# A change to a kernel

A Trainium2 kernel in raw Bass. Each change is traced through the code before it is run; then its result is given, and at the end why.

## The inputs

The reference program's inputs, by name, type and shape:

~~~text
x: float32 [6250, 256]
src: int32 [100000]
dst: int32 [100000]
edge_type_16: int32 [100000]
L0_gnn_relvectors: float32 [16, 256]
L0_gnn_w_ih: float32 [768, 256]
L0_gnn_w_hh: float32 [768, 256]
L0_gnn_b_ih: float32 [768]
L0_gnn_b_hh: float32 [768]
L0_ffn_sW1: float32 [256, 256]
L0_ffn_sb1: float32 [256]
L0_ffn_sW2: float32 [256, 128]
L0_ffn_sb2: float32 [128]
L0_ffn_sW3: float32 [128, 256]
L0_ffn_sb3: float32 [256]
L0_ffn_eW1: float32 [4, 256, 128]
L0_ffn_eb1: float32 [4, 128]
L0_ffn_eW2: float32 [4, 128, 64]
L0_ffn_eb2: float32 [4, 64]
L0_ffn_eW3: float32 [4, 64, 256]
L0_ffn_eb3: float32 [4, 256]
L0_ffn_gW: float32 [256, 4]
L0_ffn_gb: float32 [4]
L1_gnn_W: float32 [256, 256]
L1_gnn_b: float32 [256]
L1_ffn_Wr: float32 [256, 8]
L1_ffn_br: float32 [8]
L1_ffn_ln_g: float32 [8, 256]
L1_ffn_ln_b: float32 [8, 256]
L1_ffn_W1: float32 [8, 256, 1024]
L1_ffn_b1: float32 [8, 1024]
L1_ffn_W2: float32 [8, 1024, 256]
L1_ffn_b2: float32 [8, 256]
~~~

## The kernel

This version passes the check below. Parts that the changes do not touch are left out, as marked.

~~~python
from contextlib import ExitStack
import concourse.bass as bass
from concourse import mybir
F32 = mybir.dt.float32
F16 = mybir.dt.float16
FR = mybir.dt.float32r
I32 = mybir.dt.int32
ALU = mybir.AluOpType
ACT = mybir.ActivationFunctionType
AX = mybir.AxisListType.X
ds = bass.ds
P = 128
# ... lines 13 to 25 left out
CHUNKS = EP * EJ
U = 4
M = 8
MH = 8
LANDED = 4
BLOCKS = CHUNKS // U
PASS = -(-(BLOCKS + M) // M) * M
SPAN = 1024
KCOLS = (1 + PASS) * U
# ... lines 35 to 54 left out
def program(nc, a, out):
    assert NT == GROUPS * GW + 1 and EP * EJ * P >= NE and BLOCKS % LANDED == 0 and BLOCKS % 2 == 0 and M == MH and PASS % M == 0
    def narrow(value, low, high):
        return nc.s_assert_within(value, low, high, skip_runtime_bounds_check_because=LOOP)
    with ExitStack() as ctx:
        def sem(name):
            return ctx.enter_context(nc.semaphore(name))
# ... lines 62 to 64 left out
        free_after = nc.dram_tensor("free_after", (NT, PASS), I32).ap()
# ... lines 66 to 89 left out
        srcT = sb("srcT", [P, CHUNKS], I32, graph)
        windows = sb("windows", [1, 3 * NT], I32, graph)
        passes = sb("passes", [1, 1], I32, graph)
        frees = sb("frees", [1, PASS], I32, graph)
# ... lines 94 to 105 left out
        def settled(eng):
            eng.sem_inc(waits_passed, 1)
# ... lines 108 to 134 left out
        def ln_variance(dve, chain, var_ready, w, w0, stats_, mean_var_):
            settled(dve)
# ... lines 137 to 139 left out
            settled(dve)
# ... lines 141 to 163 left out
        def layer_buffers(n, where):
            return (sb(f"rows{n}", [P, M * U, (PITCH, ROW)[n]], F16, where),
                    sb(f"onehot{n}", [P, MH * U, P], F16, where), sb(f"spare{n}", [P, 1], F32, where),
# ... lines 167 to 212 left out
        upto, upto_i, base_i, free_i = (hot_words[:, k * PASS:(k + 1) * PASS] for k in range(4))
        upto_i, base_i, free_i = (v.bitcast(I32) for v in (upto_i, base_i, free_i))
        at_block = hot_words[:, 4 * PASS:6 * PASS].rearrange("p (k d) -> p k d", d=PASS)
# ... lines 216 to 256 left out
        with nc.Block() as block:
# ... lines 258 to 285 left out
            def _(pool):
# ... lines 287 to 291 left out
                nc.gpsimd.iota(upto_i[:, :], pattern=[[1, PASS]], base=0, channel_multiplier=0).then_inc(iotas, 1)
                nc.gpsimd.iota(base_i[:, :], pattern=[[1, PASS]], base=MH - M + 1, channel_multiplier=PASS).then_inc(iotas, 1)
# ... lines 294 to 373 left out
            def _(dve):
# ... lines 375 to 380 left out
                for edge in (slice(0, U), slice(U + CHUNKS, KCOLS)):
# ... lines 382 to 411 left out
                for n in range(3):
                    dst = (dstT, srcT, typeT)[n]
                    c0 = 0 if n == 1 else U
# ... lines 415 to 426 left out
                chain.link(nc.vector.tensor_single_scalar(coli[0:NT, 2:4], coli[0:NT, 0:2], U.bit_length() - 1,
# ... lines 428 to 454 left out
                chain.link(nc.vector.scalar_tensor_tensor(top, nth, float(PASS), last, ALU.mult, ALU.add))
                chain.link(nc.vector.tensor_scalar(top[:, 0:1], top[:, 0:1], 0.0, None, ALU.max))
                top = scan(top, first, ALU.max)
                chain.link(nc.vector.tensor_scalar(last, nth, float(PASS), 1.0, ALU.mult, ALU.subtract))
                chain.link(nc.vector.tensor_tensor(last, last, bump, ALU.mult))
                chain.link(nc.vector.tensor_tensor(top[:, 0:NT - 1], top[:, 0:NT - 1], last[:, 1:NT], ALU.max))
                chain.link(nc.vector.tensor_scalar(top[:, NT - 1:NT], nth[:, NT - 1:NT], float(PASS), float(BLOCKS - 1),
# ... lines 462 to 469 left out
                chain.link(nc.vector.tensor_scalar(last, nth, -float(PASS), 1.0, ALU.mult, ALU.add))
# ... lines 471 to 474 left out
                chain.link(nc.vector.scalar_tensor_tensor(bump[:, 1:NT], nth[:, 1:NT], -float(PASS), top[:, 0:NT - 1],
# ... lines 476 to 485 left out
                nc.vector.tensor_tensor(free_i[0:NT, :], bank[7][0:NT, 2 * P:2 * P + PASS], base_i[0:NT, :],
# ... lines 487 to 512 left out
                for c in range(C):
                    turned += 1
                    dve.wait_ge(raw_turned, turned)
                    nc.vector.tensor_scalar(gcnT[:, c, :], bank[(turned - 1) % 6][:, 0:D], 1.0 / SCALE, None,
                                            ALU.mult).then_inc(raw_copied, 1)
                chain.link(nc.vector.tensor_tensor(brz[:, :], bih[:, 0:4], bhh[:, 0:4], ALU.add))
                chain.end()
                variance_chain, rstd_chain = Chain(dve, "variance_chain", 1), Chain(dve, "rstd_chain", 1)
                dve.wait_ge(x_loaded, 16)
                dve.wait_ge(x_tail_loaded, 16)
                def stages(g, w, buffers):
                    stats_, mean_var_, stdev_, rstd_, h4_, part_ = buffers
                    def variance():
                        variance_chain.begin(g)
                        ln_variance(dve, variance_chain, s_var, w, g * GW, stats_, mean_var_)
                    def normalise():
                        rstd_chain.begin(g)
                        ln_rstd_(dve, rstd_chain, s_std, g, w, stdev_, rstd_)
                        nc.vector.tensor_copy(ln_mean[:, ds(g * GW, w)], mean_var_[:, 0:w, 0])
                        nc.vector.tensor_scalar(ln_rstd[:, ds(g * GW, w)], rstd_[:, 0:w], 1.0 / SCALE, None, ALU.mult)
                        dve.wait_ge(s_hi, TURN_CREDIT + 2 * g - 2)
                        ln_apply(g * GW, w, h4_, mean_var_, rstd_).then_inc(s_h, 1)
                    def first_rest():
                        dve.wait_ge(s_h, g + 1)
                        for half, lo, k in halves(w):
                            dve.wait_ge(s_hi, TURN_CREDIT + 2 * g + half + 1)
                            nc.vector.tensor_tensor(part_[:, lo:lo + k, D:2 * D], h4_[:, lo:lo + k, :],
                                                    part_[:, lo:lo + k, 0:D], ALU.subtract).then_inc(s_lo, 1)
                    return [variance, normalise, first_rest]
                table1_groups(dve, stages)
            @block.tensor
            def _(pe):
                pe.wait_ge(consts_ready, 7)
                for n in range(3):
                    pe.wait_ge(edges_float, n + 1)
                    for half in range(2):
                        j0, k = (0, 4) if half == 0 else (4, 3)
                        for j in range(k):
                            j_ = EJ - 1 - (j0 + j)
                            last = nc.tensor.matmul(bank[2 * n + half][:, j * EP:(j + 1) * EP],
                                                    edge_f[n][0:EP, j_ * P:(j_ + 1) * P], mirror[0:EP, :],
                                                    start=True, stop=True, skip_group_check=True)
                        last.then_inc(edges_turned, 1)
                pe.wait_ge(lohi_ready, 1)
                for n in range(2):
                    last = nc.tensor.transpose(bank[6][0:NT, n * EP:(n + 1) * EP], lohi[0:EP, n, :],
                                               ident[0:EP, 0:EP])
                last.then_inc(lohi_turned, 1)
                pe.wait_ge(col_ready, 1)
                for n in range(2):
                    last = nc.tensor.matmul(bank[7][0:1, n * NT:(n + 1) * NT], col[0:NT, 5 + n:6 + n], ident[0:NT, 0:NT],
                                            start=True, stop=True)
                last.then_inc(row_ready, 1)
                pe.wait_ge(col_ready, 2)
                for n, row in enumerate((3, 4)):
                    last = nc.tensor.matmul(bank[7][0:NT, 2 * NT + n:2 * NT + n + 1], tables[0:1, row, :], ones[0:1, 0:1],
                                            start=True, stop=True)
                last.then_inc(row_ready, 1)
                pe.wait_ge(col_ready, 3)
                for n in range(2):
                    last = nc.tensor.matmul(bank[7][0:NT, 2 * P:2 * P + PASS], on_pass[0:NT, n, :], at_block[0:NT, n, :],
                                            start=n == 0, stop=n == 1)
                last.then_inc(row_ready, 1)
                pe.wait_ge(loads_done, 16 * weights["loads"])
                pe.wait_ge(edges_copied, 6)
                turned = 0
                for n, blocks in enumerate((6, 6, 2)):
                    for c in range(C):
                        for j0 in range(0, blocks, 4):
                            k = min(4, blocks - j0)
                            if turned >= 6:
                                pe.wait_ge(raw_copied, turned - 5)
                            for j in range(k):
                                last = nc.tensor.transpose(bank[turned % 6][:, j * P:(j + 1) * P],
                                                           wraw[n][:, j0 + j, c * P:(c + 1) * P], ident[:, :])
                            last.then_inc(raw_turned, 1)
                            turned += 1
        setup.close()
        class Gather:
            def __init__(self, name, table, with_types):
                self.table, self.with_types = table, with_types
                self.pitch = PITCH if with_types else ROW
                self.landed = [sem(f"{name}_rows_landed{m}") for m in range(LANDED)]
                self.rows_ready = sem(name + "_rows_ready")
                self.frees = sem(name + "_frees")
                self.used = sem(name + "_used")
                self.hot = sem(name + "_onehot_ready")
                self.done = sem(name + "_window_done")
                self.evacuated = sem(name + "_window_evacuated")
        def window_first(eng, t):
            return eng.value_load(windows[0:1, ds(t, 1)], min_val=0, max_val=NT * PASS)
        def ring(eng, n, blocks):
            return narrow(eng.snap((n % blocks) * U), 0, (blocks - 1) * U)
        def pool_chunks(pool, q):
            count = pool.value_load(passes[0:1, 0:1], min_val=1, max_val=NT)
            with pool.Fori(0, count) as p:
                pool.dma_start(frees[:, :], free_after[ds(p, 1), :]).then_inc(q.frees, 16)
                pool.wait_ge(q.frees, p * 16 + 16)
                settled(pool)
                def ready(i, blocks):
                    pool.wait_ge(q.landed[i % LANDED],
                                 p * (BLOCKS // LANDED * 16 * U) + (i // LANDED + 1) * (16 * U))
                    pool.sem_inc(q.rows_ready, blocks)
# ... lines 616 to 625 stand in the diff
                            out=rows[:, k % (M * U), 0:ROW], out_offset=None, in_=q.table,
# ... lines 627 to 634 stand in the diff
                with dve.If(blocks > MH):
                    dve_onehots_of(dve, q, t, MH, blocks)
            else:
                dve_onehots_of(dve, q, t, 0, dve.value_load(early[0:1, ds(t, 1)], min_val=1, max_val=MH))
        def dve_onehots_of(dve, q, t, j0, j1):
            opening = window_first(dve, t)
            before = dve.snap(opening + t)
            first = narrow(dve.value_load(windows[0:1, ds(t + 2 * NT, 1)]), 0, PASS)
            base = tbase[:, ds(t, 1)]
            if q.with_types:
                types = rows[:, :, :].rearrange("p s (c r) -> p (s c) r", r=RELS)
            def block_onehots(j):
                n = dve.snap(before + j)
                k = narrow(dve.snap((first + j) * U), 0, KCOLS - U)
                slot = ring(dve, n, MH)
                dve.wait_ge(q.used, n + 1)
                last = nc.vector.scalar_tensor_tensor(
                    onehot[:, ds(slot, U), :], iota_row[:, :].unsqueeze(1).to_broadcast([P, U, P]), base,
                    dstT[:, ds(k, U)].unsqueeze(2).to_broadcast([P, U, P]), ALU.add, ALU.is_equal)
                if q.with_types:
                    first_use = 1 if j0 > 0 or isinstance(t, int) and t == 0 else (j + (MH - 1)) // MH
                    at = dve.snap(ring(dve, dve.snap(opening + j), M) * (PITCH // RELS) + (PITCH // RELS - 1) - first_use)
                    at = narrow(at, 0, ((M - 1) * U + 1) * (PITCH // RELS) - 1)
                    last = nc.vector.tensor_tensor(
                        types[:, ds(at, U, PITCH // RELS), :],
                        iota_row[:, 0:RELS].unsqueeze(1).to_broadcast([P, U, RELS]),
                        typeT[:, ds(k, U)].unsqueeze(2).to_broadcast([P, U, RELS]), ALU.is_equal)
                last.then_inc(q.hot, 1)
            with dve.Fori(j0, j1) as j:
                block_onehots(j)
        def pe_window(pe, q, t, acc):
            first = window_first(pe, t)
            blocks = pe.value_load(windows[0:1, ds(t + NT, 1)], min_val=1, max_val=PASS + 1)
            ring_rows, hots = (ring_[:, :, :].rearrange("p s d -> p (s d)") for ring_ in (rows, onehot))
            width = D + RELS if q.with_types else D
            nc.tensor.matmul(acc[:, 0:width], zlhs, zrhs[:, 0:width], start=True, stop=False, skip_group_check=True)
            with pe.Fori(0, blocks) as j:
                m = pe.snap(first + j)
                n = pe.snap(m + t)
                slot, hot_slot = ring(pe, m, M), ring(pe, n, MH)
                row0 = narrow(pe.snap(slot * q.pitch), 0, (M - 1) * U * q.pitch)
                hot0 = narrow(pe.snap(hot_slot * P), 0, (MH - 1) * U * P)
                pe.wait_ge(q.hot, n + 1)
                pe.wait_ge(q.rows_ready, m + 1)
                for s in range(U):
                    hot = hots[:, ds(hot0 + s * P, P)]
                    for at, cols in ((0, D), (D, width)):
                        last = nc.tensor.matmul(acc[:, 0:cols], hot, ring_rows[:, ds(row0 + (s * q.pitch + at), cols)],
                                                start=False, stop=False, skip_group_check=True)
                last.then_inc(q.used, 1)
            nc.tensor.matmul(acc[:, 0:RELS], zlhs, zrhs[:, 0:RELS], start=False, stop=True,
                             skip_group_check=True).then_inc(q.done, 1)
        def pe_windows(pe, q, g, i, banks):
            t = first_window(g) + i
            only = isinstance(g, int) and g == 0
            if q.with_types and i == GW - 1:
                pe.wait_ge(q.evacuated, first_window(g) + 1)
            if not q.with_types and not (isinstance(t, int) and t < GW):
                pe.wait_ge(q.evacuated, t + 1 - GW)
            if not q.with_types and only:
                i = GW - 1
            pe_window(pe, q, t, banks[i])
        def router_buffers(name, where):
            f = {k: sb(f"{name}_{k}", [P, GW, E1], F32, where) for k in ("lg", "ex", "p", "c", "eq1", "eq2", "p2")}
            f.update({k: sb(f"{name}_{k}", [P, GW], F32, where) for k in ("m", "m1", "m2", "i", "s", "w1", "w2", "e")})
            return f
        def router_logits(f, chain, logits, bias, w, experts):
            lg = f["lg"][:, 0:w, 0:experts]
            chain.link(nc.vector.tensor_tensor(lg, logits.rearrange("p (t e) -> p t e", e=experts),
                                               bias[:, :].unsqueeze(1).to_broadcast([P, w, experts]), ALU.add))
            chain.link(nc.vector.tensor_reduce(f["m"][:, 0:w], lg, AX, ALU.max))
            m = f["m"][:, 0:w].unsqueeze(2).to_broadcast([P, w, experts])
            return nc.vector.tensor_tensor(lg, lg, m, ALU.subtract)
        def router_choice(f, chain, w, experts):
            def wide(v):
                return v[:, 0:w].unsqueeze(2).to_broadcast([P, w, experts])
            ex, p, c, eq1, eq2, p2 = (f[k][:, 0:w, 0:experts] for k in ("ex", "p", "c", "eq1", "eq2", "p2"))
            index = ts_idx[:, 0:w, 0:experts]
            chain.link(nc.vector.tensor_reduce(f["s"][:, 0:w], ex, AX, ALU.add))
            chain.link(nc.vector.reciprocal(f["s"][:, 0:w], f["s"][:, 0:w]))
# ... lines 715 to 808 left out
        def turn(g, w, b0, b1, ready, done, pe):
            pe.wait_ge(S[ready], g + 1)
# ... lines 811 to 1428 left out
        def expert_ready(eng):
            def ready(b, e, pair):
                eng.wait_ge(X["weights_ready"], e * 2 + 2)
                eng.wait_ge(X["first_small_loaded"], 16 * SMALL)
                eng.wait_ge(X["small_loaded"], e * (16 * SMALL) + CREDIT)
            return ready
# ... lines 1435 to 1440 left out
        with nc.Block() as block:
            @block.sync
            def _(sp):
                sp.sem_inc(X["small_loaded"], CREDIT)
                load_raw(sp, 1)
                with sp.Fori(0, E1 // 2) as pair:
                    for b in range(2):
                        e = pair * 2 + b
                        sp.wait_ge(X["expert_done"], e + CREDIT)
                        settled(sp)
                        def next_small():
                            sp.wait_ge(X["weights_ready"], e * 2 + 4)
                            settled(sp)
# ... lines 1454 to 1458 left out
            def _(pool):
# ... lines 1460 to 1466 left out
                def shift_to(n, at):
                    shift.begin(n + 1)
                    pool.wait_ge(X["y_ready"], n * SUB + 1)
                    settled(pool)
                    for newer, older in ((to_mid[:, :], to_old), (to_new[:, :], to_mid), (to_list[:, at], to_new)):
                        shift.link(nc.gpsimd.tensor_copy(older[:, :], newer))
                        settled(pool)
                def load(n, at):
                    pool.wait_ge(X["xs_turned"], n + CREDIT)
                    settled(pool)
                    nc.gpsimd.tensor_copy(rows_of[:, :], from_list[:, at]).then_inc(X["rows_known"], 1)
                    pool.wait_ge(X["rows_known"], n + 1)
                    settled(pool)
                    for s in range(SUB):
                        nc.gpsimd.indirect_dma_start(
                            out=xs[:, s, :], out_offset=None, in_=normal,
                            in_offset=bass.IndirectOffsetOnAxis(rows_of[:, s:s + 1], axis=0)).then_inc(X["xs_loaded"], 16)
                def store(n):
                    for s in range(SUB):
                        pool.wait_ge(X["y_ready"], n * SUB + s + 1)
                        settled(pool)
                        nc.gpsimd.indirect_dma_start(
                            out=results, out_offset=bass.IndirectOffsetOnAxis(to_old[:, s:s + 1], axis=0),
                            in_=ys[:, s, :], in_offset=None).then_inc(X["y_out"], 16)
# ... lines 1491 to 1670 left out
~~~

## The check

Each version is built for the chip and then run in the instruction-level simulator with its race detector on. The run must end, and the outputs must be finite and agree with the reference within bounds. A version can fail by a data race, a semaphore race, a deadlock, NaN or inf, wrong values, a read of memory that it has not written, or a refusal by the build. The simulator fills memory that was never written with NaN and refuses most reads of bytes that still belong to an earlier tile.

## Change 1, to the kernel above

~~~diff
--- before.py
+++ after.py
@@ -616,10 +616,14 @@
                 def free(i):
                     pool.wait_ge(q.used, pool.value_load(frees[0:1, i:i + 1], min_val=1, max_val=NT * (PASS + 1) + MH))
                     settled(pool)
+                def paced(i):
+                    pool.wait_ge(q.landed[i % LANDED],
+                                 p * (BLOCKS // LANDED * 16 * U) + i // LANDED * (16 * U) + 16 * (U - 1))
+                    settled(pool)
                 free(0)
                 for i in range(BLOCKS):
                     for s in range(U):
-                        if i % 2 == 1 and s == U // 2:
+                        if i > 0 and s == (U // 2 if i % 2 == 1 else 1):
                             ready(i - 1, 1)
                         k = i * U + s
                         nc.gpsimd.indirect_dma_start(
@@ -627,8 +631,9 @@
                             in_offset=bass.IndirectOffsetOnAxis(srcT[:, k:k + 1], axis=0)).then_inc(q.landed[i % LANDED], 16)
                     if i + 1 < BLOCKS:
                         free(i + 1)
-                    if i % 2 == 1:
-                        ready(i, 1 if i < BLOCKS - 1 else 1 + PASS - BLOCKS)
+                    if i % 2 == 1 and i + 1 < BLOCKS:
+                        paced(i)
+                ready(BLOCKS - 1, 1 + PASS - BLOCKS)
         def dve_onehots(dve, q, t, late):
             if late:
                 blocks = dve.value_load(windows[0:1, ds(t + NT, 1)], min_val=1, max_val=PASS + 1)
~~~

### Trace

1. The diff, in order.
 - Hunk 1 adds `paced(i)`. It waits on `q.landed[i % LANDED]` at pass base + `i // LANDED * 64 + 48`, then calls `settled(pool)`.
 - Hunk 1 also widens the mid-block `ready(i - 1, 1)`: odd i still at s = 2, and now even i > 0 at s = 1.
 - Hunk 2 removes `ready(i, ...)` after each odd block, calls `paced(i)` there except on the last block, and puts `ready(BLOCKS - 1, 1 + PASS - BLOCKS)` after the loop.
 - No buffer, bank, shape or gather operand changes.

2. Publication of rows, first trips. Block 0: four gathers add 64 to landed[0], then `free(1)`. Block 1: two gathers, `ready(0)` waits landed[0] >= 64 and rows_ready becomes 1, two more gathers, `free(2)`, `paced(1)`. Block 2: one gather, `ready(1)` waits landed[1] >= 64 and rows_ready becomes 2. Block 3: two gathers, `ready(2)` waits landed[2] >= 64, rows_ready 3. Block 4: one gather, then `ready(3)` waits landed[3] >= 64. Every block is published once and in order.

3. Last trip. `BLOCKS % 2 == 0` makes BLOCKS - 1 odd, so `ready(BLOCKS - 2)` comes at s = 2 and the call after the loop publishes the last block with 1 + PASS - BLOCKS. The total is BLOCKS - 1 + 1 + PASS - BLOCKS = PASS, as before. The count expected by `pe.wait_ge(q.rows_ready, m + 1)` therefore stands.

4. Does the later `ready(i)` starve the PE while `free` waits? At `free(i + 1)` the old code had published blocks through i - 1: for odd i by the s = 2 call, for even i by the odd block's closing call. The new code has also published through i - 1 for both parities, the even case at s = 1. `free(0)` of the next pass comes after the final ready. No `free` sees fewer rows than before, so no new cycle forms with `q.used`.

5. Can `paced` hang? For i = 1 its bound is 48 and four issued gathers bring 64. For i = 5 it is 64 + 48 = 112, with 128 due. For i = 7 it is landed[3] >= 112, with 128 due. Pass p adds `p * (BLOCKS // LANDED * 64)`, exactly one pass's increments. The bound is always reached.

6. Does the PE read rows before they land? It goes by `rows_ready`, raised only after the full 64-step bound in `ready`. Block i + 4 shares the semaphore of block i, and its first gather follows `ready(i)`: block 4's gathers are issued after `ready(0)` in block 1. At each `ready`, then, only that block's four increments can bring the value to its bound, so all four are needed. Row data stays ordered. Slot reuse still passes `free`.

7. Outstanding gathers: the old code had at most six before a mid-block wait (block 0 plus two of block 1). The new code has one possibly unfinished gather after `paced`, plus one, then up to four of the even block plus two of the odd. Six again, so descriptor load does not grow.

8. What meets the bound in `paced(1)`? Four gathers of block 1 all carry `.then_inc(q.landed[i % LANDED], 16)` on landed[1]. At least the last two were issued after the previous `ready`, and none of the four has been waited for individually. The value goes 0 to 64 and the wait asks for 48. Gathers 0, 1, 2 may supply it; so may 0, 1, 3, or partial counts from all four.

9. Does queue order fix which three? The Trainium skill's page "DMA: Bandwidth & Descriptors" says that engines finish independently, that two DMAs in flight sharing one semaphore can fill each other's count, and that only the full increment proves landing. Issue on the Pool queue thus does not single out gathers 0 to 2. No wait or clear separates the fourth increment from this wait. `settled(pool)` follows the wait and adds to `waits_passed`; it does not order the increments.

10. Is the ambiguity harmless because no data hangs on `paced`? For values, yes, by step 6. A check on semaphores looks at the wait itself, though, and this wait can be met by different sets of unordered increments. The printed waits on `landed` in the passing code ask for a whole block's 64, and the semaphores rotate by LANDED so that a neighbouring block's increments cannot fill in. `paced` breaks that arrangement on its first execution.

11. Weighing: publication counts, slot reuse, liveness and row landing all close. The single remaining fault is the three-of-four wait in `paced`, present in each odd block except the last. Whether the detector orders same-queue gathers is not printed, which leaves some chance of a pass. The forecast is a semaphore race at `paced(1)`.

Verdict before the run: it fails with a semaphore race (chance of passing: 36 in 100).

### Result

The version failed with a semaphore race.

~~~text
SemaphoreRace: Pool (I-805) waits for semaphore $130 g1_rows_landed1 >= 48, which can be met by Pool (I-775) (incremented it to 16), Pool (I-778) (incremented it to 32), Pool (I-787) (incremented it to 48) and also by Pool (I-778) (incremented it to 32), Pool (I-787) (incremented it to 48), Pool (I-790) (incremented it to 64): on hardware the wait may pass after either.
~~~

## Trying a fix

Step 8 found it: `paced(1)` asks `g1_rows_landed1` for 48, which I-775, I-778, I-787 or I-778, I-787, I-790 can supply. A repair needs only whole-block waits; `ready(i)`, one gather later, already asks for all 64, so `paced` goes.

~~~diff
--- before.py
+++ after.py
@@ -617,8 +617,4 @@
                     pool.wait_ge(q.used, pool.value_load(frees[0:1, i:i + 1], min_val=1, max_val=NT * (PASS + 1) + MH))
                     settled(pool)
-                def paced(i):
-                    pool.wait_ge(q.landed[i % LANDED],
-                                 p * (BLOCKS // LANDED * 16 * U) + i // LANDED * (16 * U) + 16 * (U - 1))
-                    settled(pool)
                 free(0)
                 for i in range(BLOCKS):
@@ -632,6 +628,4 @@
                     if i + 1 < BLOCKS:
                         free(i + 1)
-                    if i % 2 == 1 and i + 1 < BLOCKS:
-                        paced(i)
                 ready(BLOCKS - 1, 1 + PASS - BLOCKS)
         def dve_onehots(dve, q, t, late):
~~~

Every remaining printed wait on `landed` needs all four increments of its block, and block i + 4 is issued only after `ready(i)`. Without `paced`, an even block's `ready` meets at most five unfinished gathers and an odd block's at most six, the old maximum. Publication still totals PASS per pass and precedes each `free` as before. A left-out limit or ordering that the first fault hid remains the risk, judged small. Chance of passing: 88 in 100.

The patched version passed the check.

The run confirms that no second fault in the check lay behind the first; the patched version was not run on a chip. The patch cures the fault: the ambiguous wait is gone, and the later publication stays. It gives up the pacing, so the next even block's first gather no longer waits for any landing of the odd block. The peak of six holds by the code, not by the run.

## Why change 1 failed

An increment that a wait for a count leaves uncounted is safe if ordered after the wait or after the counted ones; here it was neither. The message shows it. Before the change, every printed wait on `landed` took the whole block.

On a chip the early pass would likely do no harm (not run): `paced` publishes nothing, `ready` waits for 64, and `free` guards slots.

The trace in hindsight. The forecast was right. Step 8 decided it, and step 9 removed the appeal to queue order. Step 7 is false in part: "one possibly unfinished gather after `paced`". Partial counts can make up the 48, as step 8 itself says, so up to four may be unfinished. The peak of six survives, since only one more gather precedes `ready`, and it survives in the patched version too. The result settles step 11's doubt whether the detector orders gathers of the same queue: it does not order these. Steps 2, 3, 4 and 6 hold by the code, and the patched version keeps the order of `ready` and `free` that they traced; step 5's wait is gone from it.

To carry over. When a change adds a wait for part of a batch of DMAs that share one semaphore, compare its bound with every increment of that semaphore that is not ordered after the wait. If more can come than the bound asks, and the rest is not ordered after the increments that the wait counts, the wait does not say which transfers landed and it races, even if it serves only for pacing.
